# A change to a kernel

A Trainium2 kernel in Tile for eight cores. Each change is traced through the code before it is run; then its result is given, and at the end why.

## The inputs

From the reference program:

~~~python
kernel_name = 'mk_hybrid_d1_jaxref_r8_e79665'
~~~

The reference program's inputs, by name, type and shape, before any split over the cores:

~~~text
L0_attn_a_x: bfloat16 [8, 512, 128]
L0_attn_a_Wq: bfloat16 [128, 128]
L0_attn_a_bq: bfloat16 [128]
L0_attn_a_Wk: bfloat16 [128, 128]
L0_attn_a_bk: bfloat16 [128]
L0_attn_a_Wv: bfloat16 [128, 128]
L0_attn_a_bv: bfloat16 [128]
L0_attn_a_Wo: bfloat16 [128, 128]
L0_attn_a_bo: bfloat16 [128]
L0_attn_a_alpha: bfloat16 [16, 5]
L0_attn_a_phi: bfloat16 [16, 5]
L0_attn_a_temperature: bfloat16 [1]
L0_attn_a_gamma: bfloat16 [128]
L0_attn_a_beta: bfloat16 [128]
L0_attn_b_Wq: bfloat16 [128, 128]
L0_attn_b_bq: bfloat16 [128]
L0_attn_b_Wk: bfloat16 [128, 128]
L0_attn_b_bk: bfloat16 [128]
L0_attn_b_Wv: bfloat16 [128, 128]
L0_attn_b_bv: bfloat16 [128]
L0_attn_b_dist_emb: bfloat16 [511, 8]
L0_ffn_W_router: bfloat16 [128, 8]
L0_ffn_W_up: bfloat16 [8, 128, 512]
L0_ffn_W_down: bfloat16 [8, 512, 128]
L0_ffn_W_sh_up: bfloat16 [128, 512]
L0_ffn_W_sh_down: bfloat16 [512, 128]
~~~

## The kernel

This version passes the check below.

~~~python
import math
import numpy as np
import concourse.bass as bass
from concourse import mybir
F32 = mybir.dt.float32
BF = mybir.dt.bfloat16
F16 = mybir.dt.float16
I16 = mybir.dt.int16
AF = mybir.ActivationFunctionType
ALU = mybir.AluOpType
FREQS = [31.0, 37.0, 41.0, 43.0, 47.0]
NB = 4
H = 16
TWO_PI = 2.0 * math.pi
def input_shard_spec():
    return {"L0_attn_a_x": (("core_a", "core_b", "hbm"), None, None)}
def _consts():
    p = np.arange(128)
    c = {}
    c["ident"] = np.eye(128)
    c["rev"] = np.eye(128)[::-1]
    c["maskh"] = (p[:, None] // 8 == np.arange(16)[None])
    c["lq"] = (p[:, None] % 8 == p[None] % 8)
    lk = np.zeros((128, 2, 128))
    for hf in range(2):
        lk[:, hf, :] = (p[:, None] % 8 == hf * 4 + p[None] % 4)
    c["lk"] = lk.reshape(128, 256)
    c["mq"] = (np.arange(16)[None] == 15 - p[:, None] // 8)
    c["mk"] = (np.arange(32)[None] == 31 - p[:, None] // 4)
    pad = np.zeros((128, 512))
    for h in range(16):
        for d in range(8):
            pad[h * 8 + d, (h // 4) * 128 + 32 * (h % 4) + d] = 1
    c["pad"] = pad
    r9 = np.zeros((128, 128)); r10 = np.zeros((128, 128)); r8 = np.zeros((128, 128)); ro = np.zeros((128, 128))
    for h in range(16):
        r9[h, 32 * (h % 4) + 9] = 1
        r10[h, 32 * (h % 4) + 10] = 1
    for g in range(4):
        r8[0, 32 * g + 8] = 192
        for r in (8, 9, 10):
            ro[0, 32 * g + r] = 1
    c["r9"], c["r10"], c["r8"], c["ro"] = r9, r10, r8, ro
    pr = np.zeros((128, 128))
    for h in range(16):
        for d in range(8):
            pr[h * 8 + d, 32 * (h % 4) + d] = 1
    c["pr"] = pr
    c["tm"] = (np.arange(4)[None] == p[:, None] // 32)
    tm5 = np.zeros((128, 4, 5))
    for h in range(16):
        tm5[h, h // 4, :] = 1
    c["tm5"] = tm5.reshape(128, 20)
    c["id32"] = (p[:, None] % 32 == np.arange(32)[None])
    c["sm"] = (p[:, None] // 32 == np.arange(4)[None])
    names = ["sm", "id32", "ident", "rev", "maskh", "lq", "lk", "mq", "mk", "pad", "r9", "r10", "r8", "ro", "pr", "tm", "tm5"]
    off, parts, o = {}, [], 0
    for n in names:
        a = np.asarray(c[n], np.float32)
        off[n] = (o, a.shape[1])
        o += a.shape[1]
        parts.append(a)
    return np.concatenate(parts, 1).astype(np.float16), off
def kernel(tc, ins, outs):
    nc = tc.nc
    out = outs[0]
    cst_np, coff = _consts()
    cst_d = nc.inline_tensor(cst_np, name="kconst")
    from contextlib import ExitStack
    with ExitStack() as es:
        E = es.enter_context
        sb = E(tc.sbuf_pool(name="sb", bufs=1))
        wk = E(tc.sbuf_pool(name="wk", bufs=2))
        wks = E(tc.sbuf_pool(name="wks", bufs=8))
        psu = E(tc.psum_pool(name="psu", bufs=4))
        wk3 = E(tc.sbuf_pool(name="wk3", bufs=3))
        wk1 = E(tc.sbuf_pool(name="wk1", bufs=1))
        ps = E(tc.psum_pool(name="ps", bufs=1))
        psm = E(tc.psum_pool(name="psm", bufs=2))
        dr = E(tc.tile_pool(name="dr", bufs=1, space=bass.MemoryType.DRAM))
        nc.scalar.preload_act_table_set("silu_and_others")
        x_bf = sb.tile([128, NB, 128], BF, name="x_bf")
        xsrc = ins["L0_attn_a_x"][0].rearrange("(b p) d -> p b d", p=128)
        nc.sync.dma_start(out=x_bf[:], in_=xsrc)
        cst = sb.tile([128, cst_np.shape[1]], F16, name="cst")
        nc.scalar.dma_start(out=cst[:], in_=cst_d[:, :])
        def C(n):
            o, w = coff[n]
            return cst[:, o:o + w]
        wn = sb.tile([128, 7, 128], BF, name="wn")
        bcol_bf = sb.tile([128, 4], BF, name="bcol_bf")
        small = sb.tile([128, 1], BF, name="small")
        phi = sb.tile([128, 5], BF, name="phi")
        alf = sb.tile([128, 5], BF, name="alf")
        brow = sb.tile([128, 5, 128], BF, name="brow")
        de = sb.tile([128, 4, 8], BF, name="de")
        nc.vector.memset(phi[:], 0.0)
        nc.vector.memset(alf[:], 0.0)
        nc.vector.memset(de[:], 0.0)
        wnames = ["a_Wk", "a_Wq", "a_Wv", "a_Wo", "b_Wk", "b_Wq", "b_Wv"]
        nc.sync.dma_start(out=wn[:, 0, :], in_=ins["L0_attn_a_Wk"][:, :])
        nc.scalar.dma_start(out=wn[:, 1, :], in_=ins["L0_attn_a_Wq"][:, :])
        nc.sync.dma_start(out=bcol_bf[:, 0:1], in_=ins["L0_attn_a_bk"][:].unsqueeze(1))
        nc.scalar.dma_start(out=bcol_bf[:, 1:2], in_=ins["L0_attn_a_bq"][:].unsqueeze(1))
        nc.sync.dma_start(out=phi[0:16, :], in_=ins["L0_attn_a_phi"][:, :])
        nc.scalar.dma_start(out=small[:, 0:1], in_=ins["L0_attn_a_temperature"][:].partition_broadcast(128))
        nc.sync.dma_start(out=alf[0:16, :], in_=ins["L0_attn_a_alpha"][:, :])
        nc.scalar.dma_start(out=wn[:, 2, :], in_=ins["L0_attn_a_Wv"][:, :])
        nc.sync.dma_start(out=brow[:, 0, :], in_=ins["L0_attn_a_bv"][:].partition_broadcast(128))
        for i in range(3, 7):
            nc.sync.dma_start(out=wn[:, i, :], in_=ins["L0_attn_" + wnames[i]][:, :])
        for i, n in enumerate(["b_bk", "b_bq"]):
            nc.sync.dma_start(out=bcol_bf[:, 2 + i:3 + i], in_=ins["L0_attn_" + n][:].unsqueeze(1))
        for i, n in enumerate(["a_bo", "a_gamma", "a_beta", "b_bv"]):
            nc.sync.dma_start(out=brow[:, 1 + i, :], in_=ins["L0_attn_" + n][:].partition_broadcast(128))
        nc.sync.dma_start(out=de[:, 0:3, :], in_=ins["L0_attn_b_dist_emb"][0:384, :].rearrange("(c p) d -> p c d", p=128))
        nc.sync.dma_start(out=de[0:127, 3, :], in_=ins["L0_attn_b_dist_emb"][384:511, :])
        wr = sb.tile([128, 8], BF, name="wr")
        nc.sync.dma_start(out=wr[:], in_=ins["L0_ffn_W_router"][:, :])
        wup = sb.tile([128, 9, 512], BF, name="wup")
        wdn = sb.tile([128, 36, 128], BF, name="wdn")
        nc.sync.dma_start(out=wup[:, 0:8, :], in_=ins["L0_ffn_W_up"][:, :, :].rearrange("e d h -> d e h"))
        nc.sync.dma_start(out=wup[:, 8, :], in_=ins["L0_ffn_W_sh_up"][:, :])
        nc.sync.dma_start(out=wdn[:, 0:32, :], in_=ins["L0_ffn_W_down"][:, :, :].rearrange("e (c p) d -> p (e c) d", p=128))
        nc.sync.dma_start(out=wdn[:, 32:36, :], in_=ins["L0_ffn_W_sh_down"][:, :].rearrange("(c p) d -> p c d", p=128))
        nhalf = sb.tile([128, 4], F32, name="nhalf")
        nc.gpsimd.memset(nhalf[:], -0.5)
        phalf = sb.tile([128, 8], F32, name="phalf")
        nc.gpsimd.memset(phalf[:], 0.5)
        ones = sb.tile([128, 128], F16, name="ones")
        nc.gpsimd.memset(ones[:], 1.0)
        zeros = sb.tile([128, 128], F16, name="zeros")
        nc.gpsimd.memset(zeros[:], 0.0)
        va = sb.tile([128, NB, H, 9], F16, name="va")
        nc.gpsimd.memset(va[:], 1.0)
        vb = sb.tile([128, NB, H, 9], F16, name="vb")
        nc.gpsimd.memset(vb[:], 1.0)
        def layer_stats(xins):
            n = len(xins)
            mv = wk.tile([128, 4, 2], F32, name="mv")
            for i, xin in enumerate(xins):
                st = wk.tile([128, 6], F32, name=f"st{i}")
                nc.vector.bn_stats(out=st[:], in_=xin)
                nc.vector.bn_aggr(out=mv[:, i, :], in_=st[:])
            rs = wk.tile([128, 2, 4], F32, name="rs")
            nc.gpsimd.tensor_scalar(out=rs[:, 0, 0:n], in0=mv[:, 0:n, 1], scalar1=1.0, scalar2=1e-5, op0=ALU.mult, op1=ALU.add)
            nc.gpsimd.tensor_tensor(out=rs[:, 1, 0:n], in0=rs[:, 0, 0:n], in1=nhalf[:, 0:n], op=ALU.pow)
            return mv, rs
        def layernorm(xin, dst):
            mv, rs = layer_stats([xin])
            nc.vector.tensor_scalar(out=dst, in0=xin, scalar1=mv[:, 0, 0:1], scalar2=rs[:, 1, 0:1], op0=ALU.subtract, op1=ALU.mult)
        def transpose16(src, dst, eng=None):
            pt = psm.tile([128, 128], F16, name="m")
            nc.tensor.transpose(pt[:], src, C("ident"))
            nc.vector.tensor_copy(out=dst, in_=pt[:])
        mvA, rsA = layer_stats([x_bf[:, b, :] for b in range(NB)])
        padb = sb.tile([128, 512], BF, name="padb")
        nc.scalar.copy(out=padb[:], in_=C("pad"))
        identb = sb.tile([128, 128], BF, name="identb")
        nc.scalar.copy(out=identb[:], in_=C("ident"))
        wkq = sb.tile([128, 2, 512], BF, name="wkq")
        for w in range(2):
            pw = psu.tile([128, 512], F32, name="u")
            nc.tensor.matmul(pw[:], lhsT=wn[:, w, :], rhs=padb[:], start=True, stop=True)
            nc.scalar.copy(out=wkq[:, w, :], in_=pw[:])
        bcol = sb.tile([128, 4], F32, name="bcol")
        nc.vector.tensor_copy(out=bcol[:, 0:2], in_=bcol_bf[:, 0:2])
        tmp = sb.tile([128, 2], F32, name="tmp")
        nc.vector.tensor_scalar(out=tmp[:, 0:1], in0=small[:, 0:1], scalar1=-1.0, scalar2=None, op0=ALU.mult)
        nc.vector.tensor_tensor(out=tmp[:, 0:1], in0=tmp[:, 0:1], in1=small[:, 0:1], op=ALU.max)
        nc.vector.tensor_scalar(out=tmp[:, 0:1], in0=tmp[:, 0:1], scalar1=0.1, scalar2=math.sqrt(8.0), op0=ALU.add, op1=ALU.mult)
        nc.vector.reciprocal(out=tmp[:, 1:2], in_=tmp[:, 0:1])
        phs = sb.tile([128, 5], F32, name="phs")
        rnd = sb.tile([128, 5], F32, name="rnd")
        nc.vector.tensor_scalar(out=phs[:], in0=phi[:], scalar1=1.0 / TWO_PI, scalar2=None, op0=ALU.mult)
        nc.vector.tensor_scalar(out=rnd[:], in0=phs[:], scalar1=12582912.0, scalar2=12582912.0, op0=ALU.add, op1=ALU.subtract)
        nc.vector.tensor_tensor(out=phs[:], in0=phs[:], in1=rnd[:], op=ALU.subtract)
        phm = sb.tile([128, 2, 4, 5], F16, name="phm")
        phh = sb.tile([128, 2, 5], F16, name="phh")
        nc.vector.tensor_copy(out=phh[:, 0, :], in_=phs[:])
        nc.vector.tensor_tensor(out=phh[:, 1, :], in0=phs[:], in1=phh[:, 0, :], op=ALU.subtract)
        for w in range(2):
            nc.vector.tensor_tensor(out=phm[:, w], in0=phh[:, w, :].unsqueeze(1).to_broadcast([128, 4, 5]),
                                    in1=C("tm5").rearrange("p (t f) -> p t f", f=5), op=ALU.mult)
        bm = sb.tile([128, 2, 4], F16, name="bm")
        for w in range(2):
            nc.vector.tensor_scalar(out=bm[:, w, :], in0=C("tm"), scalar1=bcol[:, w:w + 1], scalar2=None, op0=ALU.mult)
        pb = psm.tile([128, 32], F32, name="m")
        nc.tensor.matmul(pb[:, 0:8], lhsT=C("pr"), rhs=bm[:].rearrange("p w t -> p (w t)"), start=True, stop=True)
        nc.tensor.matmul(pb[:, 8:12], lhsT=C("ro"), rhs=ones[:, 0:4], start=True, stop=True)
        nc.tensor.matmul(pb[:, 12:32], lhsT=C("r9"), rhs=phm[:, 0].rearrange("p t f -> p (t f)"), start=True, stop=False)
        nc.tensor.matmul(pb[:, 12:32], lhsT=C("r10"), rhs=phm[:, 1].rearrange("p t f -> p (t f)"), start=False, stop=False)
        nc.tensor.matmul(pb[:, 12:32], lhsT=C("r8"), rhs=ones[:, 0:20], start=False, stop=True)
        pbs = sb.tile([128, 32], F32, name="pbs")
        nc.vector.tensor_copy(out=pbs[:], in_=pb[:])
        qbias = sb.tile([128, 4], F32, name="qbias")
        nc.vector.tensor_tensor(out=qbias[:], in0=pbs[:, 4:8], in1=pbs[:, 8:12], op=ALU.add)
        ksc = sb.tile([128, 5], F32, name="ksc")
        for f in range(5):
            nc.vector.tensor_scalar(out=ksc[:, f:f + 1], in0=tmp[:, 1:2], scalar1=1.0 / FREQS[f], scalar2=None, op0=ALU.mult)
        kof = sb.tile([128, 4, 5], F32, name="kof")
        nc.vector.tensor_tensor(out=kof[:], in0=pbs[:, 0:4].unsqueeze(2).to_broadcast([128, 4, 5]),
                                in1=ksc[:].unsqueeze(1).to_broadcast([128, 4, 5]), op=ALU.mult)
        nc.vector.tensor_tensor(out=kof[:], in0=kof[:], in1=pbs[:, 12:32].rearrange("p (t f) -> p t f", f=5), op=ALU.add)
        smask = sb.tile([128, 4], F32, name="smask")
        nc.vector.tensor_copy(out=smask[:], in_=C("sm"))
        xnT = sb.tile([128, 512], F16, name="xnT")
        xnA = sb.tile([128, NB, 128], F16, name="xnA")
        ptx = ps.tile([128, 512], F16, name="G")
        for b in range(NB):
            nc.vector.tensor_scalar(out=xnA[:, b, :], in0=x_bf[:, b, :], scalar1=mvA[:, b, 0:1], scalar2=rsA[:, 1, b:b + 1], op0=ALU.subtract, op1=ALU.mult)
            nc.tensor.transpose(ptx[:, b * 128:(b + 1) * 128], xnA[:, b, :], C("ident"))
        nc.vector.tensor_copy(out=xnT[:], in_=ptx[:])
        k4 = sb.tile([128, 4, 16, 4, 32], F16, name="k4")
        k5 = sb.tile([128, 4, 512], F16, name="k5")
        def k_a(t4, fast):
            pk = ps.tile([128, 512], F32, name="G") if fast else psm.tile([128, 512], F32, name="m")
            nc.tensor.matmul(pk[:], lhsT=wkq[:, 0, t4 * 128:(t4 + 1) * 128], rhs=xnT[:], start=True, stop=True)
            nc.vector.tensor_scalar(out=k5[:, t4, :], in0=pk[:], scalar1=ksc[:, 4:5], scalar2=kof[:, t4, 4:5], op0=ALU.mult, op1=ALU.add)
            for f in range(4):
                src = pk[:].rearrange("p (a b) -> p a b", b=32)
                if fast and f % 2 == 0:
                    nc.scalar.activation(out=k4[:, t4, :, f, :], in_=src, func=AF.Identity, scale=ksc[:, f:f + 1], bias=kof[:, t4, f:f + 1])
                else:
                    nc.vector.tensor_scalar(out=k4[:, t4, :, f, :], in0=src, scalar1=ksc[:, f:f + 1],
                                            scalar2=kof[:, t4, f:f + 1], op0=ALU.mult, op1=ALU.add)
        qfs = {}
        def q_a(ib):
            qf = wk.tile([128, 4, 4, 128], F16, name="qf")
            qfs[ib] = qf
            q0 = wk.tile([128, 4, 128], F16, name="q0")
            pq = psm.tile([128, 4, 128], F32, name="m")
            for t4 in range(4):
                nc.tensor.matmul(pq[:, t4, :], lhsT=wkq[:, 1, t4 * 128:(t4 + 1) * 128], rhs=xnT[:, ib * 128:(ib + 1) * 128], start=True, stop=True)
            nc.vector.tensor_tensor(out=q0[:], in0=pq[:], in1=qbias[:].unsqueeze(2).to_broadcast([128, 4, 128]), op=ALU.add)
            for e in (0, 2, 1, 3):
                yield
                nc.vector.tensor_scalar(out=qf[:, e], in0=q0[:], scalar1=smask[:, e:e + 1], scalar2=None, op0=ALU.mult)
        for _ in q_a(0):
            pass
        k_a(0, True)
        wT = sb.tile([128, 7, 128], BF, name="wT")
        msc = sb.tile([128, 16], F32, name="msc")
        acol = sb.tile([128, 2, 16], BF, name="acol")
        w4 = sb.tile([128, H, 32], BF, name="w4")
        acf = sb.tile([128, H], F32, name="acf")
        ET = sb.tile([8, 2, 1024], F16, name="ET")
        TQ = sb.tile([128, 1008], F16, name="TQ")
        TK = sb.tile([128, 2, 992], F16, name="TK")
        def setup_a2():
            alx = wk1.tile([128, 2, 128], BF, name="alx")
            nc.vector.tensor_copy(out=alx[:, 0, :].rearrange("p (f j) -> p f j", f=4), in_=alf[:, 0:4].unsqueeze(2).to_broadcast([128, 4, 32]))
            nc.vector.tensor_copy(out=alx[:, 1, :], in_=alf[:, 4:5].to_broadcast([128, 128]))
            pa = psm.tile([128, 2, 16], F32, name="m")
            for w in range(2):
                nc.tensor.matmul(pa[:, w, :], lhsT=alx[:, w, :], rhs=identb[:, 0:16], start=True, stop=True)
            nc.vector.tensor_copy(out=acol[:], in_=pa[:])
            nc.gpsimd.tensor_tensor(out=w4[:], in0=C("id32").unsqueeze(1).to_broadcast([128, H, 32]),
                                    in1=acol[:, 0, :].unsqueeze(2).to_broadcast([128, H, 32]), op=ALU.mult)
            nc.vector.tensor_copy(out=acf[:], in_=pa[:, 1, :])
            pt = psm.tile([128, 5, 128], BF, name="m")
            for i in range(2, 7):
                nc.tensor.transpose(pt[:, i - 2, :], wn[:, i, :], identb[:])
            nc.vector.tensor_copy(out=wT[:, 2:7, :], in_=pt[:])
            pv_ = psm.tile([128, NB, 128], F32, name="m")
            for b in range(NB):
                nc.tensor.matmul(pv_[:, b, :], lhsT=xnT[:, b * 128:(b + 1) * 128], rhs=wT[:, 2, :], start=True, stop=True)
            for b in range(NB):
                nc.vector.tensor_tensor(out=va[:, b, :, 0:8], in0=pv_[:, b, :].rearrange("p (h d) -> p h d", d=8),
                                        in1=brow[:, 0, :].rearrange("p (h d) -> p h d", d=8), op=ALU.add)
        def setup_b():
            nc.vector.tensor_copy(out=bcol[:, 2:4], in_=bcol_bf[:, 2:4])
            nc.vector.tensor_copy(out=msc[:], in_=C("maskh"))
            revb = wk1.tile([128, 128], BF, name="revb")
            nc.vector.tensor_copy(out=revb[:], in_=C("rev"))
            for w in range(2):
                yield
                ep = psm.tile([8, 512], F32, name="m")
                for c in range(4):
                    n = 128 if c < 3 else 127
                    lo = 128 * c if w == 0 else (383 - 128 * c if c < 3 else 0)
                    nc.tensor.matmul(ep[:, lo:lo + n], lhsT=de[:, c, :], rhs=(identb[:, 0:n] if w == 0 else revb[:, 128 - n:128]), start=True, stop=True)
                if w == 0:
                    nc.vector.tensor_copy(out=ET[:, 0, 0:256], in_=ep[:, 255:511])
                    nc.vector.tensor_copy(out=ET[:, 0, 256:767], in_=ep[:, 0:511])
                    nc.vector.tensor_copy(out=ET[:, 0, 767:1024], in_=ep[:, 510:511].to_broadcast([8, 257]))
                else:
                    nc.vector.tensor_copy(out=ET[:, 1, 0:256], in_=ep[:, 0:1].to_broadcast([8, 256]))
                    nc.vector.tensor_copy(out=ET[:, 1, 256:767], in_=ep[:, 0:511])
                    nc.vector.tensor_copy(out=ET[:, 1, 767:1023], in_=ep[:, 0:256])
                    nc.vector.tensor_copy(out=ET[:, 1, 1023:1024], in_=ep[:, 0:1])
            ed = dr.tile([2, 8, 1024], F16, name="ed")
            for w in range(2):
                nc.sync.dma_start(out=ed[w], in_=ET[:, w, :])
            yield
            e0, e1 = ed[0], ed[1]
            for a in range(16):
                nc.sync.dma_start(out=TQ[a * 8:a * 8 + 8, :], in_=e1[:, a:a + 1008])
            for a in range(32):
                nc.sync.dma_start(out=TK[a * 4:a * 4 + 4, :, :], in_=e0[:, a:a + 992].rearrange("(h d) c -> d h c", h=2))
        x1 = sb.tile([128, NB, 128], F32, name="x1")
        x2 = sb.tile([128, NB, 128], F32, name="x2")
        x3 = sb.tile([128, NB, 128], F32, name="x3")
        def step(q):
            while q:
                try:
                    return next(q[0]) or "s"
                except StopIteration:
                    q.pop(0)
            return False
        def run_bg(n):
            for _ in range(n):
                r = step(bgs)
                if r in ("w", False):
                    step(aux)
        def W(n):
            for _ in range(n):
                yield "w"
        aux = []
        bgs = []
        pend = []
        cur = {"busy": False, "pv": None}
        def flush_pair(k):
            if not pend:
                return
            ib, g, sns, pv, st = pend[0]
            if k in (0, 2):
                hh = k // 2
                h = 4 * (g // 2) + g % 2 + 2 * hh
                G = ps.tile([128, 512], F32, name="G")
                for jt in range(NB):
                    for gq in range(4):
                        nc.tensor.matmul(G[32 * gq:32 * gq + 32, jt * 128:(jt + 1) * 128], lhsT=w4[:, h, :], rhs=sns[1 + jt][:, hh, gq * 128:(gq + 1) * 128],
                                         start=True, stop=True)
                gs = wk.tile([128, 512], F32, name="gs")
                nc.vector.scalar_tensor_tensor(out=gs[:], in0=sns[0][:, hh, :], scalar=acf[:, h:h + 1], in1=G[:], op0=ALU.mult, op1=ALU.add)
                st[hh] = gs
            if k in (1, 3):
                hh = k // 2
                t = wk.tile([128, 512], F16, name="t")
                nc.scalar.activation(out=t[:], in_=st[hh][:], func=AF.Tanh, scale=0.5)
                st[hh] = t
            if k in (2, 4):
                hh = k // 2 - 1
                h = 4 * (g // 2) + g % 2 + 2 * hh
                for jt in range(NB):
                    nc.tensor.matmul(pv[:, h, :], lhsT=st[hh][:, jt * 128:(jt + 1) * 128], rhs=va[:, jt, h, :],
                                     start=False, stop=(h == H - 1 and jt == NB - 1), skip_group_check=True)
            if k == 4:
                pend.pop(0)
                if g == H // 2 - 1:
                    bgs.append(post(ib, pv))
        def attn_a(ib, qf):
            while cur["busy"]:
                run_bg(1)
            pvf = ps.tile([128, 272], F32, name="pv")
            pv = pvf[:, 0:144].rearrange("p (h d) -> p h d", d=9)
            for g in range(H // 2):
                if ib == 0 and g in (1, 3, 5):
                    k_a((g + 1) // 2, False)
                sns = []
                for f in range(5):
                    sn = wks.tile([128, 2, 512], BF, name="sn")
                    for hh in range(2):
                        u = psu.tile([128, 512], F32, name="u")
                        t4, sl = g // 2, g % 2 + 2 * hh
                        for jt in range(NB):
                            lt = k5[:, t4, jt * 128:(jt + 1) * 128] if f == 0 else k4[:, t4, 4 * (f - 1) + jt].rearrange("p f j -> p (f j)")
                            nc.tensor.matmul(u[:, jt * 128:(jt + 1) * 128], lhsT=lt, rhs=qf[:, sl, t4, :], start=True, stop=True)
                        low = u[:].bitcast(I16).rearrange("p (n two) -> p n two", two=2)[:, :, 0]
                        nc.scalar.activation(out=sn[:, hh, :], in_=low, func=AF.Sin, scale=TWO_PI / 65536.0)
                        if hh == 0:
                            run_bg(1)
                    sns.append(sn)
                    flush_pair(f)
                    if ib == 0 and g == 0 and f == 1:
                        setup_a2()
                        bgs.append(setup_b())
                    if f == 4 and g == 0:
                        nc.tensor.matmul(pvf[:], lhsT=zeros[:], rhs=xnT[:, 0:272], start=True, stop=False, skip_group_check=True)
                        for jt in range(NB):
                            nc.tensor.matmul(pvf[:, 0:144], lhsT=ones[:], rhs=va[:, jt].rearrange("p h d -> p (h d)"),
                                             start=False, stop=False, skip_group_check=True)
                        cur["pv"] = pvf
                    run_bg(1)
                pend.append((ib, g, sns, pv, {}))
        def post(ib, pv):
            den = wk.tile([128, H], F32, name="den")
            nc.vector.tensor_scalar(out=den[:], in0=pv[:, :, 8], scalar1=2e-10, scalar2=None, op0=ALU.add)
            nc.vector.reciprocal(out=den[:], in_=den[:])
            o = wk.tile([128, 128], F16, name="o")
            nc.vector.tensor_tensor(out=o[:].rearrange("p (h d) -> p h d", d=8), in0=pv[:, :, 0:8],
                                    in1=den[:].unsqueeze(2).to_broadcast([128, H, 8]), op=ALU.mult)
            yield from W(4)
            oT = wk.tile([128, 128], F16, name="oT")
            transpose16(o[:], oT[:])
            yield from W(2)
            py = psm.tile([128, 128], F32, name="m")
            nc.tensor.matmul(py[:], lhsT=oT[:], rhs=wT[:, 3, :], start=True, stop=True)
            y = wk.tile([128, 128], F32, name="y")
            nc.vector.tensor_tensor(out=y[:], in0=py[:], in1=brow[:, 1, :], op=ALU.add)
            mv, rs = layer_stats([y[:]])
            nc.vector.tensor_scalar(out=y[:], in0=y[:], scalar1=mv[:, 0, 0:1], scalar2=rs[:, 1, 0:1], op0=ALU.subtract, op1=ALU.mult)
            xb = wk.tile([128, 128], F32, name="xb")
            nc.gpsimd.tensor_tensor(out=xb[:], in0=x_bf[:, ib, :], in1=brow[:, 3, :], op=ALU.add)
            nc.vector.tensor_tensor(out=y[:], in0=y[:], in1=brow[:, 2, :], op=ALU.mult)
            nc.vector.tensor_tensor(out=x1[:, ib, :], in0=y[:], in1=xb[:], op=ALU.add)
            yield from W(3)
            cur["busy"] = ib < NB - 1
            yield from ffn(x1[:, ib, :], x2[:, ib, :], ib == NB - 1)
            cur["busy"] = False
            aux.append(qkv_b(ib))
        def ffn(xin, xout, tail=False):
            xn = wk.tile([128, 128], F16, name="xn")
            layernorm(xin, xn[:])
            yield from W(12)
            xT = wk.tile([128, 9, 128], F16, name="xT")
            transpose16(xn[:], xT[:, 8, :])
            yield from W(3)
            pl = psm.tile([128, 8], F32, name="m")
            nc.tensor.matmul(pl[:], lhsT=xT[:, 8, :], rhs=wr[:], start=True, stop=True)
            lg = wk.tile([128, 8], F32, name="lg")
            nc.vector.tensor_copy(out=lg[:], in_=pl[:])
            mx = wk.tile([128, 8], F32, name="mx")
            nc.vector.max(out=mx[:], in_=lg[:])
            pr = wk.tile([128, 8], F32, name="pr")
            nc.scalar.activation(out=pr[:], in_=lg[:], func=AF.Tanh, scale=0.5)
            nc.vector.tensor_scalar(out=pr[:], in0=pr[:], scalar1=0.5, scalar2=0.5, op0=ALU.mult, op1=ALU.add)
            cb = wk.tile([128, 8], F32, name="cb")
            sm = wk.tile([128, 1], F32, name="sm")
            nc.vector.scalar_tensor_tensor(out=cb[:], in0=lg[:], scalar=mx[:, 1:2], in1=pr[:], op0=ALU.is_ge, op1=ALU.mult, accum_out=sm[:])
            nc.vector.tensor_scalar(out=sm[:], in0=sm[:], scalar1=1e-6, scalar2=None, op0=ALU.add)
            nc.vector.reciprocal(out=sm[:], in_=sm[:])
            nc.vector.tensor_scalar(out=cb[:], in0=cb[:], scalar1=sm[:], scalar2=None, op0=ALU.mult)
            nc.gpsimd.tensor_tensor(out=cb[:], in0=cb[:], in1=phalf[:], op=ALU.pow)
            yield from W(14)
            dg = wk.tile([128, 8, 128], F16, name="dg")
            for e in range(8):
                if e == 4:
                    yield
                nc.vector.tensor_scalar(out=dg[:, e, :], in0=C("ident"), scalar1=cb[:, e:e + 1], scalar2=None, op0=ALU.mult)
            yield from W(3)
            for hf in range(2):
                px = psm.tile([128, 512], F32, name="m")
                nc.tensor.matmul(px[:], lhsT=xn[:], rhs=dg[:, 4 * hf:4 * hf + 4, :].rearrange("p e n -> p (e n)"), start=True, stop=True)
                nc.vector.tensor_copy(out=xT[:, 4 * hf:4 * hf + 4, :].rearrange("p e n -> p (e n)"), in_=px[:])
                yield
            py = ps.tile([128, 128], F32, name="G") if tail else None
            order = [8, 0, 1, 2, 3, 4, 5, 6, 7]
            hs = {}
            for n in range(11):
                if n < 9:
                    e = order[n]
                    pu = psm.tile([128, 4, 128], F32, name="m")
                    for c in range(4):
                        nc.tensor.matmul(pu[:, c, :], lhsT=wup[:, e, c * 128:(c + 1) * 128], rhs=xT[:, e, :], start=True, stop=True)
                    r = wk.tile([128, 512], BF, name="r")
                    if tail and e % 2:
                        nc.scalar.activation(out=r[:], in_=pu[:].rearrange("p c n -> p (c n)"), func=AF.Relu)
                    else:
                        nc.vector.tensor_scalar(out=r[:], in0=pu[:].rearrange("p c n -> p (c n)"), scalar1=0.0, scalar2=None, op0=ALU.max)
                    h2 = wk3.tile([128, 512], BF, name="h2")
                    (nc.vector if tail else nc.gpsimd).tensor_tensor(out=h2[:], in0=r[:], in1=r[:], op=ALU.mult)
                    hs[n] = h2
                    yield
                if n >= 2:
                    e = order[n - 2]
                    py_ = py[:] if tail else cur["pv"][:, 144:272]
                    for c in range(4):
                        nc.tensor.matmul(py_, lhsT=hs[n - 2][:, c * 128:(c + 1) * 128], rhs=wdn[:, e * 4 + c, :],
                                         start=(tail and e == 8 and c == 0), stop=(e == 7 and c == 3), skip_group_check=True)
                yield
                if n % 2:
                    yield "w"
            nc.vector.tensor_tensor(out=xout, in0=py_, in1=xin, op=ALU.add)
            yield
        kTs = sb.tile([128, NB, 128], F16, name="kTs")
        qTb = sb.tile([128, NB, 128], F16, name="qTb")
        kd = sb.tile([128, NB, 2, H, 128], F16, name="kd")
        def qkv_b(ib):
            xn = wk.tile([128, 128], F16, name="xnq")
            layernorm(x2[:, ib, :], xn[:])
            yield from W(7)
            xT = wk.tile([128, 128], F16, name="xTb")
            yield
            transpose16(xn[:], xT[:])
            yield from W(3)
            pk = psm.tile([128, 3, 128], F32, name="m")
            nc.tensor.matmul(pk[:, 0, :], lhsT=wT[:, 4, :], rhs=xT[:], start=True, stop=True)
            nc.tensor.matmul(pk[:, 1, :], lhsT=wT[:, 5, :], rhs=xT[:], start=True, stop=True)
            nc.tensor.matmul(pk[:, 2, :], lhsT=xT[:], rhs=wT[:, 6, :], start=True, stop=True)
            yield
            kq = wk.tile([128, 128], F16, name="kq")
            nc.vector.tensor_scalar(out=kq[:], in0=pk[:, 0, :], scalar1=bcol[:, 2:3], scalar2=None, op0=ALU.add)
            nc.vector.tensor_scalar(out=qTb[:, ib, :], in0=pk[:, 1, :], scalar1=bcol[:, 3:4], scalar2=None, op0=ALU.add)
            nc.vector.tensor_scalar(out=kTs[:, ib, :], in0=pk[:, 0, :], scalar1=bcol[:, 2:3], scalar2=1.0 / math.sqrt(8.0), op0=ALU.add, op1=ALU.mult)
            nc.vector.tensor_tensor(out=vb[:, ib, :, 0:8], in0=pk[:, 2, :].rearrange("p (h d) -> p h d", d=8),
                                    in1=brow[:, 4, :].rearrange("p (h d) -> p h d", d=8), op=ALU.add)
            km = wk1.tile([128, H, 128], F16, name="km")
            def kmask(q4):
                for h in range(4 * q4, 4 * q4 + 4):
                    nc.vector.tensor_scalar(out=km[:, h, :], in0=kq[:], scalar1=msc[:, h:h + 1], scalar2=None, op0=ALU.mult)
            yield
            kmask(0)
            yield
            for q4 in range(4):
                yield
                if q4 < 3:
                    kmask(q4 + 1)
                for hf in range(2):
                    pe = psm.tile([128, 512], F32, name="m")
                    nc.tensor.matmul(pe[:], lhsT=C("lk")[:, hf * 128:(hf + 1) * 128], rhs=km[:, 4 * q4:4 * q4 + 4, :].rearrange("p h i -> p (h i)"), start=True, stop=True)
                    nc.vector.tensor_tensor(out=kd[:, ib, hf, 4 * q4:4 * q4 + 4, :].rearrange("p h (a b) -> p (h a) b", b=32),
                                            in0=pe[:].rearrange("p (a b) -> p a b", b=32),
                                            in1=C("mk").unsqueeze(1).to_broadcast([128, 16, 32]), op=ALU.mult)
                    if hf == 0:
                        yield
        def q_b(ib):
            qmb = wk.tile([128, H, 128], F16, name="qmb")
            qd = wk.tile([128, H, 128], F16, name="qd")
            qb[ib] = (qmb, qd)
            nc.gpsimd.tensor_tensor(out=qmb[:], in0=qTb[:, ib, :].unsqueeze(1).to_broadcast([128, H, 128]),
                                    in1=C("maskh").unsqueeze(2).to_broadcast([128, H, 128]), op=ALU.mult)
            yield
            for q4 in range(4):
                pd = psm.tile([128, 512], F32, name="m")
                nc.tensor.matmul(pd[:], lhsT=C("lq"), rhs=qmb[:, 4 * q4:4 * q4 + 4, :].rearrange("p h i -> p (h i)"), start=True, stop=True)
                nc.vector.tensor_tensor(out=qd[:, 4 * q4:4 * q4 + 4, :].rearrange("p h (a b) -> p (h a) b", b=16),
                                        in0=pd[:].rearrange("p (a b) -> p a b", b=16),
                                        in1=C("mq").unsqueeze(1).to_broadcast([128, 32, 16]), op=ALU.mult)
                yield
        def score_b(jb, ib, hf):
            qmb, qd = qb[ib]
            S = [psu.tile([128, 512], F32, name="u") for _ in range(2)]
            for b in range(2):
                h0 = 8 * hf + 4 * b
                nc.tensor.matmul(S[b][:], lhsT=kTs[:, jb, :], rhs=qmb[:, h0:h0 + 4, :].rearrange("p h i -> p (h i)"),
                                 start=True, stop=False, skip_group_check=True)
            run_bg(2)
            for I in range(8):
                c0 = 128 * jb - 16 * (8 * ib + I) + 496
                for b in range(2):
                    h0 = 8 * hf + 4 * b
                    nc.tensor.matmul(S[b][:].rearrange("p (h i) -> p h i", h=4)[:, :, 16 * I:16 * I + 16],
                                     lhsT=TQ[:, c0:c0 + 128], rhs=qd[:, h0:h0 + 4, 16 * I:16 * I + 16],
                                     start=False, stop=False, skip_group_check=True)
            run_bg(2)
            for b in range(2):
                for hh in range(4):
                    h = 8 * hf + 4 * b + hh
                    for kf in range(2):
                        for g in range(4):
                            c1 = 128 * ib - (128 * jb + 32 * g) + 480
                            nc.tensor.matmul(S[b][32 * g:32 * g + 32, hh * 128:(hh + 1) * 128],
                                             lhsT=kd[:, jb, kf, h, 32 * g:32 * g + 32], rhs=TK[:, kf, c1:c1 + 128],
                                             start=False, stop=(hh == 3 and kf == 1), skip_group_check=True)
            p = wk.tile([128, 8, 128], BF, name="p")
            for b in range(2):
                nc.scalar.activation(out=p[:, 4 * b:4 * b + 4, :].rearrange("p h i -> p (h i)"), in_=S[b][:], func=AF.Exp)
            return p
        def value_b(jb, ib, hf, p):
            if jb == 0 and hf == 0 and ib in (0, 3):
                pvt[0] = ps.tile([128, 3, H, 9], F32, name="pv")
                nc.tensor.matmul(pvt[0][:].rearrange("p b h d -> p (b h d)"), lhsT=zeros[:], rhs=vb[:, 0:3].rearrange("p b h d -> p (b h d)"),
                                 start=True, stop=False, skip_group_check=True)
            pvB = pvt[0]
            for hh in range(8):
                h = 8 * hf + hh
                nc.tensor.matmul(pvB[:, ib % 3, h, :], lhsT=p[:, hh, :], rhs=vb[:, jb, h, :], start=False,
                                 stop=(jb == NB - 1 and hf == 1 and hh == 7), skip_group_check=True)
            if jb < NB - 1 or hf == 0:
                return
            den = wk.tile([128, H], F32, name="den")
            nc.vector.reciprocal(out=den[:], in_=pvB[:, ib % 3, :, 8])
            y = wk.tile([128, 128], F32, name="y")
            nc.vector.tensor_tensor(out=y[:].rearrange("p (h d) -> p h d", d=8), in0=pvB[:, ib % 3, :, 0:8],
                                    in1=den[:].unsqueeze(2).to_broadcast([128, H, 8]), op=ALU.mult)
            nc.vector.tensor_tensor(out=x3[:, ib, :], in0=y[:], in1=x2[:, ib, :], op=ALU.add)
            bgs.append(finish_b(ib))
        def finish_b(ib):
            res = wk.tile([128, 128], BF, name="res")
            yield from ffn(x3[:, ib, :], res[:], True)
            every = wk.tile([128, 8, 128], BF, name="every")
            with tc.collective(replica_groups=[list(range(8))], shared_outs=[every[:]], sems=1) as cc:
                (recv,) = cc.sems
                cc.remote_dma_broadcast_einops(every[:], res[:], remote_sem=recv, repeat="R p f -> S p R f")
                cc.wait_inc(recv, 16, acquire=[every[:]])
            nc.sync.dma_start(out=out.rearrange("r (b p) d -> b p r d", p=128)[ib], in_=every[:])
            yield
        qb = {}
        with tc.manual_schedule(engines={mybir.EngineType.PE, mybir.EngineType.Activation}):
            for ib in range(NB):
                while ib > 0 and ib not in qfs:
                    step(aux)
                while any(a.__name__ == "q_a" for a in aux):
                    step(aux)
                if ib < NB - 1:
                    aux.insert(0, q_a(ib + 1))
                attn_a(ib, qfs[ib])
            for k in range(5):
                flush_pair(k)
            pvt = [None]
            while len(bgs) > 1 or len(aux) > 0:
                run_bg(1)
            for _ in q_b(0):
                pass
            units = [(j, i) for i in (0, 1) for j in range(3)] + [(3, 0), (3, 1)] + [(j, i) for i in (2, 3) for j in range(4)]
            PRE = {(0, 0): 1, (3, 1): 2, (1, 2): 3}
            prev = None
            for jb, ib in units:
                if (jb, ib) in PRE:
                    bgs.insert(0, q_b(PRE[(jb, ib)]))
                if (jb, ib) == (3, 0):
                    while bgs or aux:
                        run_bg(1)
                while ib not in qb or (ib in qb and jb == 0 and bgs and bgs[0].__name__ == "q_b"):
                    run_bg(1)
                for hf in range(2):
                    p = score_b(jb, ib, hf)
                    if prev:
                        value_b(*prev)
                    prev = (jb, ib, hf, p)
                    run_bg(3)
        value_b(*prev)
        while bgs:
            run_bg(1)
~~~

## The check

Each version is built for the chip and then run in the instruction-level simulator with its race detector on. The run must end, and the outputs must be finite and agree with the reference within bounds. A version can fail by a data race, a semaphore race, a deadlock, NaN or inf, wrong values, a read of memory that it has not written, or a refusal by the build. The simulator fills memory that was never written with NaN and refuses most reads of bytes that still belong to an earlier tile. Tile gives a tile its slot at its first write; tiles of one tag take their slots in the order in which the code first writes them, while other ready work may be reordered; a deadlock over slots is found when the kernel is built.

## Change 1, to the kernel above

~~~diff
--- before.py
+++ after.py
@@ -213,17 +213,21 @@
         nc.vector.tensor_copy(out=xnT[:], in_=ptx[:])
         k4 = sb.tile([128, 4, 16, 4, 32], F16, name="k4")
         k5 = sb.tile([128, 4, 512], F16, name="k5")
+        kdone = set()
         def k_a(t4, fast):
             pk = ps.tile([128, 512], F32, name="G") if fast else psm.tile([128, 512], F32, name="m")
             nc.tensor.matmul(pk[:], lhsT=wkq[:, 0, t4 * 128:(t4 + 1) * 128], rhs=xnT[:], start=True, stop=True)
+            yield
             nc.vector.tensor_scalar(out=k5[:, t4, :], in0=pk[:], scalar1=ksc[:, 4:5], scalar2=kof[:, t4, 4:5], op0=ALU.mult, op1=ALU.add)
             for f in range(4):
+                yield
                 src = pk[:].rearrange("p (a b) -> p a b", b=32)
                 if fast and f % 2 == 0:
                     nc.scalar.activation(out=k4[:, t4, :, f, :], in_=src, func=AF.Identity, scale=ksc[:, f:f + 1], bias=kof[:, t4, f:f + 1])
                 else:
                     nc.vector.tensor_scalar(out=k4[:, t4, :, f, :], in0=src, scalar1=ksc[:, f:f + 1],
                                             scalar2=kof[:, t4, f:f + 1], op0=ALU.mult, op1=ALU.add)
+            kdone.add(t4)
         qfs = {}
         def q_a(ib):
             qf = wk.tile([128, 4, 4, 128], F16, name="qf")
@@ -238,7 +242,8 @@
                 nc.vector.tensor_scalar(out=qf[:, e], in0=q0[:], scalar1=smask[:, e:e + 1], scalar2=None, op0=ALU.mult)
         for _ in q_a(0):
             pass
-        k_a(0, True)
+        for _ in k_a(0, True):
+            pass
         wT = sb.tile([128, 7, 128], BF, name="wT")
         msc = sb.tile([128, 16], F32, name="msc")
         acol = sb.tile([128, 2, 16], BF, name="acol")
@@ -311,7 +316,7 @@
         def run_bg(n):
             for _ in range(n):
                 r = step(bgs)
-                if r in ("w", False):
+                if r in ("w", False) and aux:
                     step(aux)
         def W(n):
             for _ in range(n):
@@ -319,6 +324,7 @@
         aux = []
         bgs = []
         pend = []
+        lock, qdone, kvdone = [], set(), set()
         cur = {"busy": False, "pv": None}
         def flush_pair(k):
             if not pend:
@@ -356,8 +362,10 @@
             pvf = ps.tile([128, 272], F32, name="pv")
             pv = pvf[:, 0:144].rearrange("p (h d) -> p h d", d=9)
             for g in range(H // 2):
-                if ib == 0 and g in (1, 3, 5):
-                    k_a((g + 1) // 2, False)
+                while ib == 0 and g // 2 not in kdone:
+                    step(aux)
+                if ib == 0 and g == 3:
+                    bgs.append(setup_b())
                 sns = []
                 for f in range(5):
                     sn = wks.tile([128, 2, 512], BF, name="sn")
@@ -375,7 +383,6 @@
                     flush_pair(f)
                     if ib == 0 and g == 0 and f == 1:
                         setup_a2()
-                        bgs.append(setup_b())
                     if f == 4 and g == 0:
                         nc.tensor.matmul(pvf[:], lhsT=zeros[:], rhs=xnT[:, 0:272], start=True, stop=False, skip_group_check=True)
                         for jt in range(NB):
@@ -391,7 +398,7 @@
             o = wk.tile([128, 128], F16, name="o")
             nc.vector.tensor_tensor(out=o[:].rearrange("p (h d) -> p h d", d=8), in0=pv[:, :, 0:8],
                                     in1=den[:].unsqueeze(2).to_broadcast([128, H, 8]), op=ALU.mult)
-            yield from W(4)
+            yield from W(3)
             oT = wk.tile([128, 128], F16, name="oT")
             transpose16(o[:], oT[:])
             yield from W(2)
@@ -413,7 +420,7 @@
         def ffn(xin, xout, tail=False):
             xn = wk.tile([128, 128], F16, name="xn")
             layernorm(xin, xn[:])
-            yield from W(12)
+            yield from W(6)
             xT = wk.tile([128, 9, 128], F16, name="xT")
             transpose16(xn[:], xT[:, 8, :])
             yield from W(3)
@@ -424,7 +431,9 @@
             mx = wk.tile([128, 8], F32, name="mx")
             nc.vector.max(out=mx[:], in_=lg[:])
             pr = wk.tile([128, 8], F32, name="pr")
+            yield from W(3)
             nc.scalar.activation(out=pr[:], in_=lg[:], func=AF.Tanh, scale=0.5)
+            yield from W(2)
             nc.vector.tensor_scalar(out=pr[:], in0=pr[:], scalar1=0.5, scalar2=0.5, op0=ALU.mult, op1=ALU.add)
             cb = wk.tile([128, 8], F32, name="cb")
             sm = wk.tile([128, 1], F32, name="sm")
@@ -433,7 +442,7 @@
             nc.vector.reciprocal(out=sm[:], in_=sm[:])
             nc.vector.tensor_scalar(out=cb[:], in0=cb[:], scalar1=sm[:], scalar2=None, op0=ALU.mult)
             nc.gpsimd.tensor_tensor(out=cb[:], in0=cb[:], in1=phalf[:], op=ALU.pow)
-            yield from W(14)
+            yield from W(6)
             dg = wk.tile([128, 8, 128], F16, name="dg")
             for e in range(8):
                 if e == 4:
@@ -445,6 +454,9 @@
                 nc.tensor.matmul(px[:], lhsT=xn[:], rhs=dg[:, 4 * hf:4 * hf + 4, :].rearrange("p e n -> p (e n)"), start=True, stop=True)
                 nc.vector.tensor_copy(out=xT[:, 4 * hf:4 * hf + 4, :].rearrange("p e n -> p (e n)"), in_=px[:])
                 yield
+            while lock:
+                yield "w"
+            lock.append(1)
             py = ps.tile([128, 128], F32, name="G") if tail else None
             order = [8, 0, 1, 2, 3, 4, 5, 6, 7]
             hs = {}
@@ -473,6 +485,7 @@
                 if n % 2:
                     yield "w"
             nc.vector.tensor_tensor(out=xout, in0=py_, in1=xin, op=ALU.add)
+            lock.pop()
             yield
         kTs = sb.tile([128, NB, 128], F16, name="kTs")
         qTb = sb.tile([128, NB, 128], F16, name="qTb")
@@ -515,13 +528,15 @@
                                             in1=C("mk").unsqueeze(1).to_broadcast([128, 16, 32]), op=ALU.mult)
                     if hf == 0:
                         yield
+            yield
+            kvdone.add(ib)
         def q_b(ib):
             qmb = wk.tile([128, H, 128], F16, name="qmb")
             qd = wk.tile([128, H, 128], F16, name="qd")
             qb[ib] = (qmb, qd)
             nc.gpsimd.tensor_tensor(out=qmb[:], in0=qTb[:, ib, :].unsqueeze(1).to_broadcast([128, H, 128]),
                                     in1=C("maskh").unsqueeze(2).to_broadcast([128, H, 128]), op=ALU.mult)
-            yield
+            yield from W(10)
             for q4 in range(4):
                 pd = psm.tile([128, 512], F32, name="m")
                 nc.tensor.matmul(pd[:], lhsT=C("lq"), rhs=qmb[:, 4 * q4:4 * q4 + 4, :].rearrange("p h i -> p (h i)"), start=True, stop=True)
@@ -529,6 +544,7 @@
                                         in0=pd[:].rearrange("p (a b) -> p a b", b=16),
                                         in1=C("mq").unsqueeze(1).to_broadcast([128, 32, 16]), op=ALU.mult)
                 yield
+            qdone.add(ib)
         def score_b(jb, ib, hf):
             qmb, qd = qb[ib]
             S = [psu.tile([128, 512], F32, name="u") for _ in range(2)]
@@ -576,7 +592,7 @@
             nc.vector.tensor_tensor(out=y[:].rearrange("p (h d) -> p h d", d=8), in0=pvB[:, ib % 3, :, 0:8],
                                     in1=den[:].unsqueeze(2).to_broadcast([128, H, 8]), op=ALU.mult)
             nc.vector.tensor_tensor(out=x3[:, ib, :], in0=y[:], in1=x2[:, ib, :], op=ALU.add)
-            bgs.append(finish_b(ib))
+            (bgs if ib % 2 == 0 else aux).append(finish_b(ib))
         def finish_b(ib):
             res = wk.tile([128, 128], BF, name="res")
             yield from ffn(x3[:, ib, :], res[:], True)
@@ -589,31 +605,27 @@
             yield
         qb = {}
         with tc.manual_schedule(engines={mybir.EngineType.PE, mybir.EngineType.Activation}):
+            aux.extend([k_a(1, False), k_a(2, False), k_a(3, False)])
             for ib in range(NB):
-                while ib > 0 and ib not in qfs:
-                    step(aux)
-                while any(a.__name__ == "q_a" for a in aux):
+                while ib not in qfs or any(a.__name__ == "q_a" for a in aux):
                     step(aux)
                 if ib < NB - 1:
-                    aux.insert(0, q_a(ib + 1))
+                    aux.append(q_a(ib + 1))
+                else:
+                    aux.extend([q_b(0), q_b(1)])
                 attn_a(ib, qfs[ib])
             for k in range(5):
                 flush_pair(k)
+                run_bg(2)
             pvt = [None]
-            while len(bgs) > 1 or len(aux) > 0:
-                run_bg(1)
-            for _ in q_b(0):
-                pass
-            units = [(j, i) for i in (0, 1) for j in range(3)] + [(3, 0), (3, 1)] + [(j, i) for i in (2, 3) for j in range(4)]
-            PRE = {(0, 0): 1, (3, 1): 2, (1, 2): 3}
-            prev = None
+            units = [(0, 0), (1, 0), (0, 1), (1, 1), (2, 0), (2, 1), (0, 2), (1, 2), (2, 2), (3, 0), (3, 1), (3, 2), (0, 3), (1, 3), (2, 3), (3, 3)]
+            started, prev = set(), None
             for jb, ib in units:
-                if (jb, ib) in PRE:
-                    bgs.insert(0, q_b(PRE[(jb, ib)]))
-                if (jb, ib) == (3, 0):
-                    while bgs or aux:
-                        run_bg(1)
-                while ib not in qb or (ib in qb and jb == 0 and bgs and bgs[0].__name__ == "q_b"):
+                if (jb, ib) == (2, 0):
+                    aux.insert(0, q_b(2))
+                if (jb, ib) == (3, 1):
+                    aux.insert(0, q_b(3))
+                while not (ib in qdone and jb in kvdone):
                     run_bg(1)
                 for hf in range(2):
                     p = score_b(jb, ib, hf)
@@ -621,6 +633,6 @@
                         value_b(*prev)
                     prev = (jb, ib, hf, p)
                     run_bg(3)
-        value_b(*prev)
-        while bgs:
+            value_b(*prev)
+        while bgs or aux:
             run_bg(1)
~~~

### Trace

1. Hunks in order.
- `k_a` becomes a generator with five yields and a `kdone` set. It touches `pk` (psm "m" or ps "G"), `k5` and `k4`. `k_a(0, True)` is drained in place.
- `run_bg` guards `step(aux)`; `lock`, `qdone` and `kvdone` are added.
- `attn_a`: the `k_a` calls become a wait on `kdone`, and `setup_b` moves to g == 3 of ib 0.
- `post` and `ffn`: the W counts change, and a `lock` surrounds the up/down loop (ps "G", or the "pv" columns 144:272).
- `qkv_b` ends with `kvdone.add`; `q_b` waits W(10) and ends with `qdone.add`.
- `value_b` puts `finish_b` for odd ib into `aux`.
- The driver: `k_a(1..3)` go to `aux`, `q_a` is appended, `q_b(0)` and `q_b(1)` are queued at ib 3, the unit order is new, and `q_b(2)`/`q_b(3)` start at (2, 0)/(3, 1). These touch wk tags "qmb" and "qd" and psu tag "u".

2. `k_a`. Could a k4 read precede its write? For ib 0, `while ib == 0 and g // 2 not in kdone: step(aux)` runs before group g reads `t4 = g // 2`. `kdone.add(t4)` follows the last of the five writes. t4 = 0 is drained before `attn_a(0)`. For g = 2 there have been 20 `run_bg` calls on an empty `bgs`, each a step of `aux`, and `k_a(1)` needs six. `pk` stays live across yields, but its remaining readers are `nc.vector.tensor_scalar` (fast is False), and these need only `ksc`, `kof` and `pk`. A later "m" tile on PE may wait for them, and they wait for nothing later on PE. Closed.

3. `setup_b` at g == 3. It yields "s" three times, so it ends within four `run_bg` calls, about f = 1 of g = 3. `bcol[:, 2:4]`, `msc`, `TQ` and `TK` are first read by `qkv_b(0)` and `score_b`, all after `attn_a(0)`. Closed.

4. Does `qkv_b(1)` enter `aux` before `q_b(1)`? If not, `qTb[:, 1, :]` would be read unwritten. Yields of `post(1)`: 3 + 2 + 3 = 8. Yields of `ffn`: 6 + 3 + 3 + 2 + 6 + 1 + 3 + 2 = 26, then the n loop gives 9 + 11 + 5 = 25, then 1, making 52. The 61st step executes `aux.append(qkv_b(ib))`. `post(1)` is appended in `attn_a(2)` at g = 0, f = 4. There remain 1 + 7 × 10 = 71 `run_bg` calls in that `attn_a`. So `qkv_b(1)` is in `aux` before `aux.extend([q_b(0), q_b(1)])` at ib 3, and `aux` runs from its head. Closed.

5. The lock. `lock.append(1)` precedes `py = ps.tile(... name="G")`, and `lock.pop()` follows the add that reads `py_`. A waiter in `bgs` yields "w", which steps `aux`. An `aux` waiter yields to the holder in `bgs`. If `q_b(3)` is inserted ahead of a holder in `aux`, `q_b` never takes the lock and runs out. No endless loop in Python. Closed.

6. The "pv" tile. `value_b(0, 0, 0)` first writes `pvt[0]` in the single "pv" slot. The older `pvf` of ib 3 is last read by the first section of `post(3)`, on the Vector engine, appended at `flush_pair(4)` and stepped by the new `run_bg(2)` right after. The second `pvt[0]` is created at (0, 3, 0). `value_b(3, 2, 1)` is called after `score_b(0, 3, 0)`, and `value_b(0, 3, 0)` only after `score_b(0, 3, 1)`, so every read of the first tile is written earlier. Closed.

7. The slots of "qmb" and "qd". Each `q_b(ib)` does `qmb = wk.tile([128, H, 128], F16, name="qmb")` and `qd = wk.tile(...)`. `wk = E(tc.sbuf_pool(name="wk", bufs=2))` gives two slots per tag. Tiles are first written in the order ib = 0, 1, 2, 3. So `qmb` of ib 2 takes a slot only when `qmb` of ib 0 or ib 1 has had its last access.
Who accesses them last? `score_b(jb, ib, hf)` reads `rhs=qmb[:, h0:h0 + 4, :]` and `rhs=qd[...]` on PE for every unit with that ib.
The old order was (0..2, 0), (0..2, 1), (3, 0), (3, 1), then ib 2, with `q_b(2)` queued at (3, 1). The last use of ib 0 was the unit just before that, so the slot came free.
The new order is (0,0), (1,0), (0,1), (1,1), (2,0), (2,1), (0,2), (1,2), (2,2), (3,0), (3,1), (3,2), and so on. Units (3, 0) and (3, 1), the last uses of ib 0 and ib 1, come after (0, 2), (1, 2) and (2, 2).

8. Is that a cycle, or does it only delay? At (2, 0), `aux.insert(0, q_b(2))`; before (0, 2) the Python loop `while not (ib in qdone and jb in kvdone): run_bg(1)` runs until `q_b(2)` has been written out. This loop is about code order only, and it ends. The instructions then stand as follows:
- GpSimd `tensor_tensor(out=qmb[:] ...)` for ib 2 needs a "qmb" slot. Both are held by ib 0 and ib 1.
- Release of ib 0 needs the matmuls of `score_b(3, 0, 0)` and `score_b(3, 0, 1)`; release of ib 1 needs those of (3, 1).
- On PE, the `pd` matmuls of `q_b(2)` and the matmuls of `score_b(0, 2, 0)` read `qmb` of ib 2 and stand before `score_b(3, 0, 0)`.
PE is in `tc.manual_schedule(engines={mybir.EngineType.PE, ...})`, so its order is that of the code. The write waits for a PE matmul that stands behind matmuls waiting for the write.

9. Could reordering break the cycle? Suppose PE could be reordered. `score_b` takes two psu "u" tiles per call, with four slots, first written in code order. The "u" tiles of (3, 0) therefore come after those of (0, 2), (1, 2) and (2, 2), whose first matmul has `rhs=qmb` of ib 2. The same cycle stands without the manual order. Could `qb[0]` have been replaced by a fresh tile for (3, 0)? `qmb, qd = qb[ib]` takes the tuple stored once by `q_b(0)`; nothing rebuilds it. Could ib 3 matter? It lies behind. The cycle rests on no timing.

10. Remaining places. `finish_b(1)` and `finish_b(3)` in `aux` are drained by `while bgs or aux`. `value_b(*prev)` inside the `with` only fixes its PE place. No tile grows and no new operand kind appears, so space and operand rules raise nothing new. The finding rests on the code's `bufs=2` and its unit order.

11. Weighing. Steps 2 to 6 close. Steps 7 to 9 give a certain slot cycle: three query blocks are live at once (0, 1 and 2) in a ring of two. It arises before any instruction runs, because the build allocates slots and finds such cycles. Forecast: a deadlock over the "qmb" slot of ib 2, reported when the kernel is built.

Verdict before the run: it deadlocks (chance of passing: 3 in 100).

### Result

The version deadlocked.

~~~text
concourse.bass_interp.DeadlockException: Deadlock detected!
Tile qmb_5894 (needed by I-5896, InstTensorTensor from kernel.py::537) is waiting for a slot of tag 'qmb' (without tag= or offset=, a tile's tag is its name) of pool 'wk' (bufs=2); all of that tag's slots are held by qmb_3845, qmb_4062.
If the tiles on a line above must be live at the same time, raise bufs= for their tag or give some of them another tag.
Core 0, ins I-6068, InstMatmult from kernel.py::542 deadlocked waiting for instruction I-5896, InstTensorTensor from kernel.py::537 to complete in instruction I-6068
Core 0, ins I-6069, InstTensorTensor from kernel.py::543 deadlocked waiting for instruction I-6068, InstMatmult from kernel.py::542 to complete in instruction I-6069
Core 0, ins I-6071, InstMatmult from kernel.py::542 deadlocked waiting for instruction I-5896, InstTensorTensor from kernel.py::537 to complete in instruction I-6071
Core 0, ins I-6071, InstMatmult from kernel.py::542 deadlocked waiting for instruction I-6068, InstMatmult from kernel.py::542 to start in instruction I-6071
Core 0, ins I-6072, InstTensorTensor from kernel.py::543 deadlocked waiting for instruction I-6071, InstMatmult from kernel.py::542 to complete in instruction I-6072
Core 0, ins I-6075, InstMatmult from kernel.py::553 deadlocked waiting for instruction I-6071, InstMatmult from kernel.py::542 to start in instruction I-6075
Core 0, ins I-6076, InstMatmult from kernel.py::553 deadlocked waiting for instruction I-6075, InstMatmult from kernel.py::553 to start in instruction I-6076
Core 0, ins I-6078, InstMatmult from kernel.py::542 deadlocked waiting for instruct
~~~

## Trying a fix

Steps 7 to 9 found it: tag 'qmb' of pool 'wk' has bufs=2, `qmb_3845` and `qmb_4062` are ib 0 and ib 1, and `qmb_5894`, written by I-5896, is ib 2. The pair tile `qd` has the same shortage. Both tags need three slots.

~~~diff
--- before.py
+++ after.py
@@ -532,6 +532,6 @@
             kvdone.add(ib)
         def q_b(ib):
-            qmb = wk.tile([128, H, 128], F16, name="qmb")
-            qd = wk.tile([128, H, 128], F16, name="qd")
+            qmb = wk3.tile([128, H, 128], F16, name="qmb")
+            qd = wk3.tile([128, H, 128], F16, name="qd")
             qb[ib] = (qmb, qd)
             nc.gpsimd.tensor_tensor(out=qmb[:], in0=qTb[:, ib, :].unsqueeze(1).to_broadcast([128, H, 128]),
~~~

`wk3` has bufs=3, so ib 0, 1 and 2 fit; ib 3 is first written after the matmuls of (3, 0), the last use of ib 0. SBUF grows by 8 KiB, from about 188 to 196 KiB per partition of some 208. `qkv_b(2)` gets about 21 `aux` steps before the first unit and writes `qTb` in its 13th, so `q_b(2)` reads written data. The interleaved `ffn` generators remain the main risk. Chance of passing: 84 in 100.

The patched version passed the check.

The run confirms that three slots each for `qmb` and `qd` close the cycle, that the added 8 KiB per partition fits, and that the interleaved `ffn` generators named as the main risk pass with this order. The patched version was not run on a chip. The patch cures the fault for the check, keeps the new unit order and overlap, and gives up only SBUF space.

## Why change 1 failed

A slot is freed only after its tile's last use, so a tag needs as many slots as there are blocks live at once. The rule comes from the code and the message. Before the change the same `wk.tile` lines were protected by order: `q_b(2)` was inserted at (3, 1), just after (3, 0), the last use of block 0.

On a chip. The build stops while the instructions are being ordered, so no program exists and nothing reaches a chip.

The trace in hindsight. The forecast was right. Steps 7 and 8 decided it, and they hold. The recount of step 4 agrees: 8 + 52 = 60 yields, so the 61st step appends `qkv_b(1)`, with 71 calls available.

The trace left one place untested: `aux.insert(0, q_b(2))` at (2, 0) comes before the wait for 2 in `kvdone`, so `qkv_b(2)` had to have written `qTb[:, 2, :]` earlier. The code does not enforce this; the count of steps does. The patched version keeps that line and passes, which settles it for the simulator, as it does the questions of the lock and "pv" that steps 5 and 6 closed.

To carry over. When a change reorders the units that read per-block tiles, count the blocks between first write and last read in the new order and compare with `bufs` of that tag; check whether the releasing reads stand behind readers of the waiting tile, either in the fixed order of an engine or, as step 9 shows with "u", through the slot order of another tag.
